# A change to a kernel

A Trainium2 kernel in raw Bass. Each change is traced through the code before it is run; then its result is given, and at the end why.

## The inputs

From the reference program:

~~~python
kernel_name = 'mk_sandwich_d1_jaxref_r2_46a774'
_drawn_inputs = setup_inputs
def setup_inputs(seed: int=0):
    np.random.seed(seed)
    _w = jnp.asarray
    def _L0_attn_setup():
        import jax, jax.numpy as jnp
        import numpy as np
        from jax import lax
        B, T, D, H = (4, 2048, 512, 16)
        d = D // H
        key = jax.random.key(seed)
        k0, k1, k2, k3, k4 = jax.random.split(key, 5)
        s = 1.0 / np.sqrt(D)
        x = jax.random.normal(k0, (B, T, D), dtype=jnp.float32)
        Wv = jax.random.normal(k1, (D, D), dtype=jnp.float32) * s
        Wo = jax.random.normal(k2, (D, D), dtype=jnp.float32) * s
        Wg = jax.random.normal(k3, (H, D), dtype=jnp.float32) * s
        Wb = jax.random.normal(k4, (H, D), dtype=jnp.float32) * s
        return {'x': x, 'Wv': Wv, 'Wo': Wo, 'Wg': Wg, 'Wb': Wb}
    _L0_attn_in = _L0_attn_setup()
    def _L0_ffn_setup():
        import jax, jax.numpy as jnp
        import numpy as np
        LN_EPS = 0.001
        EPS = 1e-05
        QB = 128.0
        def ste_round(x):
            return x + jax.lax.stop_gradient(jnp.round(x) - x)
        key = jax.random.key(seed)
        k1, k2 = jax.random.split(key)
        x = jax.random.normal(k1, (4, 4096, 512), dtype=jnp.float32)
        weight = jax.random.normal(k2, (512, 512), dtype=jnp.float32) * 0.02
        ln_gamma = jnp.ones((512,), dtype=jnp.float32)
        ln_beta = jnp.zeros((512,), dtype=jnp.float32)
        return {'x': x, 'weight': weight, 'ln_gamma': ln_gamma, 'ln_beta': ln_beta}
    _L0_ffn_in = _L0_ffn_setup()
    _d = {'L0_attn_x': _L0_attn_in['x'], 'L0_attn_Wv': _L0_attn_in['Wv'], 'L0_attn_Wo': _L0_attn_in['Wo'], 'L0_attn_Wg': _L0_attn_in['Wg'], 'L0_attn_Wb': _L0_attn_in['Wb'], 'L0_ffn_weight': _L0_ffn_in['weight'], 'L0_ffn_ln_gamma': _L0_ffn_in['ln_gamma'], 'L0_ffn_ln_beta': _L0_ffn_in['ln_beta']}
    _x0 = _d['L0_attn_x']
    _d['L0_attn_x'] = jax.random.normal(jax.random.fold_in(jax.random.key(seed), 1), (4, 4096, 512), dtype=_x0.dtype)
    del _x0
    return _d
def setup_inputs(seed=0):
    import zlib
    import numpy as np
    out = dict(_drawn_inputs(seed))
    spreads = {'L0_ffn_ln_gamma': (1.0, 0.2), 'L0_ffn_ln_beta': (0.0, 0.1)}
    factors = {}
    for name, (base, spread) in spreads.items():
        noise = np.random.default_rng([zlib.crc32(name.encode()), seed]).standard_normal(out[name].shape)
        drawn = base * np.exp(spread * noise) if base else spread * noise
        out[name] = jnp.asarray(drawn.astype(out[name].dtype))
    for name, factor in factors.items():
        out[name] = (out[name] * factor).astype(out[name].dtype)
    return out
~~~

## The kernel

This version passes the check below. Parts that the changes do not touch are left out, as marked.

~~~python
from contextlib import ExitStack
import concourse.bass as bass
from concourse import mybir
ALU = mybir.AluOpType
ACT = mybir.ActivationFunctionType
AX_X = mybir.AxisListType.X
F32 = mybir.dt.float32
F16 = mybir.dt.float16
I32 = mybir.dt.int32
RMAX = bass.bass_isa.ReduceOp.max
RADD = bass.bass_isa.ReduceOp.add
P = 128
B, T, D, H = 4, 4096, 512, 16
HD = D // H
C = P // B
KB = D // P
NT = T // C
BODY = 8
HALF = C // 2
LN_EPS = 1e-5
FFN_LN_EPS = 1e-3
QB, Q_EPS = 128.0, 1e-5
NORM2_MIN = 1e-24
LN_SHIFT = 40
G = 4
NG = NT // G
PARTS3 = ((0, 0), (0, 1), (1, 0))
def setup(nc, io, k):
    with ExitStack() as ctx:
        def sb(name, shape, dt=F32):
            return ctx.enter_context(nc.sbuf_tensor(name, shape, dt))
        def sem(name):
            return ctx.enter_context(nc.semaphore(name))
# ... lines 34 to 48 left out
        banks = [ctx.enter_context(nc.psum_tensor(f"sbank{i}", [P, D], F32)) for i in range(2)]
# ... lines 50 to 58 left out
        def _(sp):
            for n, src in (("v", io["Wv"]), ("o", io["Wo"]), ("f", io["Wf"])):
                sp.dma_start(raw[n][:, :, :], src.rearrange("(k p) n -> p k n", p=P)).then_inc(loaded[n], 16)
            sp.dma_start(raw_g[0:H, :], io["Wb"]).then_inc(loaded["g"], 16)
            sp.dma_start(raw_g[H:2 * H, :], io["Wg"]).then_inc(loaded["g"], 16)
            sp.dma_start(gb_rows[0:KB, :], io["gamma"].rearrange("(k p) -> k p", p=P)).then_inc(loaded["rows"], 16)
            sp.dma_start(gb_rows[KB:2 * KB, :], io["beta"].rearrange("(k p) -> k p", p=P)).then_inc(loaded["rows"], 16)
            for dst, src in ((k["gamma_bc"], io["gamma"]), (k["beta_bc"], io["beta"])):
                sp.dma_start(dst[:, :], src.rearrange("(a n) -> a n", a=1).to_broadcast([P, D])).then_inc(loaded["bc"], 16)
            sp.wait_ge(loaded["bc"], 32)
# ... lines 69 to 173 left out
LAG_LOAD = 12
LAG_STATS = 11
LAG_VAR = 10
LAG_XHAT = 9
LAG_TURN = 9
LAG_NORM = 8
LAG_V = 7
LAG_GRAM = 6
LAG_OUT = -1
LAG_Y = -2
LAG_RES = -3
LAG_STATS2 = -4
LAG_Z = -5
LAG_XN = -6
LAG_MAX = -7
FIRST, LAST = -LAG_LOAD, NT - 1 - LAG_MAX
def attention(nc, io, k):
    with ExitStack() as ctx:
        def sb(name, shape, dt=F32):
            return ctx.enter_context(nc.sbuf_tensor(name, shape, dt))
        def bank(name):
            return ctx.enter_context(nc.psum_tensor(name, [P, D], F32))
        def sem(name):
            return ctx.enter_context(nc.semaphore(name))
        x_in = sb("x_in", [P, 4, D])
        x_res = sb("x_res", [P, 4, D])
# ... lines 200 to 214 left out
        g_exp = sb("g_exp", [P, 2, 2 * H])
        g_den = sb("g_den", [P, 2 * H])
        gates = sb("gates", [P, 8, 2 * H])
        gate = sb("gate", [P, 8, H])
        key = sb("key", [P, 2, D])
        key_t = sb("key_t", [P, 8, H, C])
        key_b = sb("key_b", [P, 8, D])
        b_mask = sb("b_mask", [P, 2, H, C])
        m_t = sb("m_t", [P, 2, H, C])
        sys = sb("sys", [P, 2, C, C])
        prod = sb("prod", [P, 2, HALF * HALF])
        t_t = sb("t_t", [P, 2, 2, H, C])
        rhs = sb("rhs", [P, 2, D])
        err = sb("err", [P, 2, D])
        state = sb("state", [P, 2, D])
        pred = sb("pred", [P, D])
        o_g = sb("o_g", [P, 2, D])
        ot = sb("ot", [P, 2, 2, KB, P], F16)
        y_sum = sb("y_sum", [P, 2])
        y_mean = sb("y_mean", [P, 4, 2])
        y_var = sb("y_var", [P, 2])
        y_sc = sb("y_sc", [P, 2, 4])
        y_n = sb("y_n", [P, 2, D])
        x1 = sb("x1", [P, 4, D])
        z_sum = sb("z_sum", [P, 2])
        z_mean = sb("z_mean", [P, 4, 2])
        z_var = sb("z_var", [P, 2])
        z_sc = sb("z_sc", [P, 2, 5])
        z = sb("z", [P, 2, D])
        xn_g = sb("xn_g", [P, D])
        xn = sb("xn", [P, 2, D])
        ps_xt, ps_ot, ps_v, ps_g = bank("ps_xt"), bank("ps_ot"), bank("ps_v"), bank("ps_g")
        ps_gram, ps_chain, ps_s, ps_y = bank("ps_gram"), bank("ps_chain"), bank("ps_s"), bank("ps_y")
        x_loaded = [sem(f"x_loaded{i}") for i in range(4)]
        res_loaded = [sem(f"res_loaded{i}") for i in range(4)]
        x1_stored = [sem(f"x1_stored{i}") for i in range(4)]
        gate_done = [sem(f"gate_done{i}") for i in range(8)]
        elim_prod = [sem(f"elim_prod{i}") for i in range(2)]
        elim_done = [sem(f"elim_done{i}") for i in range(2)]
        names = """first_gate ln_sums ln_mean ln_var ln_veps ln_rstd ln_scale xhat_done sq_done xt_psum xt_hi xt_lo
            ss_sum ss_done ln_done rn0_done rn_sq rn_half rn_done v_psum g_psum v_done gexp_done gden_done gates_done gate_moved
            key_done keyt_done keyb_done bmask_done gram_psum mt_done
            sys_done diag_done tt_done
            pred_psum rhs_done err_psum err_done s_psum state_done
            pred_done o_done ot_psum ot_hi ot_lo y_psum
            y_sums y_mean y_var y_veps y_rstd y_scale yn_done x1_done
            z_sums z_mean z_var z_gain z_veps z_rstd z_scale z_done z_kept xng_done xn_done max_done""".split()
        s = {n: sem(n) for n in names}
        def spread(a):
            return a.unsqueeze(2).to_broadcast([P, H, HD])
        def heads(a):
            return a.rearrange("p (h e) -> p h e", h=H)
        def on(base, step, lag):
            n = times(base, BODY, step + lag)
            return n, (step + lag) % BODY, not isinstance(n, int) or 0 <= n < NT
        def upto(count):
            return min(count, NT) if isinstance(count, int) else count
        def times(base, many, more):
            return more if base is None else base * many + more
        def wait(eng, semaphore, count):
            if not isinstance(count, int) or count > 0:
                eng.wait_ge(semaphore, count)
        def quads(base, step, lag):
            return times(base, BODY // 4, (step + lag) // 4)
        def eights(base, step, lag):
            return times(base, BODY // 8, (step + lag) // 8)
        def run(eng, step):
            turns = (NT - LAG_LOAD) // BODY
            for j in range(FIRST, BODY):
                step(None, j)
            with eng.Fori(1, turns) as base:
                for i in range(BODY):
                    step(base, i)
            for j in range(turns * BODY, LAST + 1):
                step(None, j)
        def later(l, part):
            def at(ring):
                return xt[:, ring % 4, part, :, :].rearrange("p k (b t) -> p k b t", b=B)
            return (at(l + 3)[:, :, :, C - 1:C], at(l)[:, :, :, 0:C - 1],
                    ps_xt[:, :].rearrange("p (k b t) -> p k b t", k=KB, b=B))
        block = ctx.enter_context(nc.Block())
        def rows(t, base, step, lag):
            return t[:, bass.ds(times(base, BODY * C, (step + lag) * C), C), :]
        def tile(t, ring):
            return t[:, ring, :]
        @block.sync
        def _(sp):
            def step(base, j):
                n, l, live = on(base, j, LAG_LOAD)
                if live:
                    wait(sp, s["xhat_done"], n - 3)
                    wait(sp, s["sq_done"], n - 3)
                    wait(sp, s["ln_sums"], n - 3)
                    sp.dma_start(tile(x_in, l % 4), rows(io["x"], base, j, LAG_LOAD)).then_inc(x_loaded[l % 4], 16)
                n, l, live = on(base, j, LAG_GRAM)
                if live:
                    wait(sp, s["gates_done"], n + 1)
                    sp.dma_start(gate[1:P, l, :], gates[0:P - 1, l, H:2 * H]).then_inc(s["gate_moved"], 16)
                    wait(sp, s["gate_moved"], n * 16 + 16)
                    if isinstance(n, int) and n == 0:
                        sp.wait_ge(s["first_gate"], 1)
                    sp.dma_start(gate[0:P:C, l, :], gates[C - 1:P:C, (l - 1) % 8, H:2 * H]).then_inc(gate_done[l], 16)
                n, l, live = on(base, j, 0)
                if live:
                    wait(sp, s["x1_done"], n - 3)
                    sp.dma_start(tile(x_res, l % 4), rows(io["x"], base, j, 0)).then_inc(res_loaded[l % 4], 16)
                n, l, live = on(base, j, LAG_STATS2)
                if live:
                    wait(sp, s["x1_done"], n + 1)
                    sp.dma_start(k["x1_dram"][bass.ds(n, 1), :, :].rearrange("a p d -> (a p) d"),
                                 x1[:, l % 4, :]).then_inc(x1_stored[l % 4], 16)
# ... lines 326 to 329 left out
        def _(pool):
            pool.memset(state[:, 0, :], 0.0).then_inc(s["state_done"], 1)
            pool.memset(gates[:, BODY - 1, :], 0.0).then_inc(s["first_gate"], 1)
            def step(base, j):
# ... lines 334 to 362 left out
                if live:
                    wait(pool, s["gates_done"], n + 1)
                    wait(pool, s["mt_done"], n - 1)
                    wait(pool, s["s_psum"], n - 7)
                    beta = gates[:, l, 0:H]
                    pool.tensor_tensor(b_mask[:, l % 2, :, :], spread(beta),
                                       k["neg_mask"][:, :].unsqueeze(1).to_broadcast([P, H, C]), ALU.mult).then_inc(s["bmask_done"], 1)
                    pool.tensor_tensor(heads(key_b[:, l, :]), heads(key[:, l % 2, :]), spread(beta),
                                       ALU.mult).then_inc(s["keyb_done"], 1)
                n, l, live = on(base, j, LAG_RES)
                if live:
                    wait(pool, s["y_var"], n + 1)
                    wait(pool, s["yn_done"], n - 1)
                    sc = y_sc[:, l % 2, :]
                    pool.tensor_tensor(sc[:, 2:3], y_var[:, l % 2:l % 2 + 1], k["attn_eps"][:, :], ALU.add).then_inc(s["y_veps"], 1)
                    wait(pool, s["y_veps"], n + 1)
                    pool.tensor_tensor(sc[:, 0:1], sc[:, 2:3], k["neg_half"][:, :], ALU.pow).then_inc(s["y_rstd"], 1)
                    wait(pool, s["y_rstd"], n + 1)
                    pool.tensor_tensor(sc[:, 1:2], y_mean[:, l % 4, 0:1], sc[:, 0:1], ALU.mult).then_inc(s["y_scale"], 1)
                n, l, live = on(base, j, LAG_V)
                if live:
                    wait(pool, s["rn_done"], n + 1)
                    wait(pool, s["keyt_done"], n - 1)
                    wait(pool, s["keyb_done"], n - 1)
                    pool.tensor_tensor(heads(key[:, l % 2, :]), heads(x_hat[:, l % 4, :]), spread(rn[:, l % 2, :]),
                                       ALU.mult).then_inc(s["key_done"], 1)
                n, l, live = on(base, j, LAG_Z)
                if live:
                    wait(pool, s["z_var"], n + 1)
                    wait(pool, s["z_done"], n - 1)
                    sc = z_sc[:, l % 2, :]
                    pool.tensor_tensor(sc[:, 2:3], z_var[:, l % 2:l % 2 + 1], k["z_gain"][:, :], ALU.mult).then_inc(s["z_gain"], 1)
                    wait(pool, s["z_gain"], n + 1)
                    pool.tensor_tensor(sc[:, 3:4], sc[:, 2:3], k["z_eps"][:, :], ALU.add).then_inc(s["z_veps"], 1)
                    wait(pool, s["z_veps"], n + 1)
                    pool.tensor_tensor(sc[:, 0:1], sc[:, 3:4], k["neg_half"][:, :], ALU.pow).then_inc(s["z_rstd"], 1)
                    wait(pool, s["z_rstd"], n + 1)
                    pool.tensor_tensor(sc[:, 1:2], z_mean[:, l % 4, 0:1], sc[:, 0:1], ALU.mult).then_inc(s["z_scale"], 1)
                    wait(pool, s["z_scale"], n + 1)
                    pool.tensor_copy(k["z_scale"][:, bass.ds(n * 2, 2)], sc[:, 0:2]).then_inc(s["z_kept"], 1)
                n, l, live = on(base, j, LAG_XN)
                if live:
                    wait(pool, s["z_done"], n + 1)
                    wait(pool, s["xn_done"], n)
                    pool.tensor_tensor(xn_g[:, :], z[:, l % 2, :], k["gamma_bc"][:, :], ALU.mult).then_inc(s["xng_done"], 1)
                    wait(pool, s["xng_done"], n + 1)
                    wait(pool, s["max_done"], n - 1)
                    pool.tensor_tensor(xn[:, l % 2, :], xn_g[:, :], k["beta_bc"][:, :], ALU.add).then_inc(s["xn_done"], 1)
                n, l, live = on(base, j, LAG_RES)
                if live:
                    wait(pool, s["yn_done"], n + 1)
                    pool.wait_ge(res_loaded[l % 4], quads(base, j, LAG_RES) * 16 + 16)
                    if not isinstance(n, int) or n >= 4:
                        pool.wait_ge(x1_stored[l % 4], quads(base, j, LAG_RES) * 16)
                    wait(pool, s["z_done"], n - 3)
                    pool.tensor_tensor(x1[:, l % 4, :], y_n[:, l % 2, :], x_res[:, l % 4, :], ALU.add).then_inc(s["x1_done"], 1)
                n, l, live = on(base, j, 0)
                if live:
                    wait(pool, s["err_done"], n + 1)
                    wait(pool, s["o_done"], n)
                    pool.tensor_tensor(pred[:, :], val[:, l, :], err[:, l % 2, :], ALU.subtract).then_inc(s["pred_done"], 1)
                    wait(pool, s["pred_done"], n + 1)
# ... lines 425 to 430 left out
        def _(act):
            def step(base, j):
                n, l, live = on(base, j, LAG_RES)
                if live:
                    wait(act, s["y_psum"], n + 1)
                    wait(act, s["y_sums"], n)
                    wait(act, s["y_mean"], n - 1)
                    nc.scalar.activation(unread["y", "sum"][:, :], ps_y[:, :], ACT.Copy,
                                         accum_out=y_sum[:, l % 2:l % 2 + 1]).then_inc(s["y_sums"], 1)
                n, l, live = on(base, j, LAG_STATS2)
                if live:
# ... lines 442 to 475 left out
                if live:
                    wait(act, s["ln_scale"], n + 1)
                    act.wait_ge(x_loaded[l % 4], quads(base, j, LAG_XHAT) * 16 + 16)
                    wait(act, s["xt_psum"], n - 3)
                    wait(act, s["key_done"], n - 3)
                    sc = ln_sc[:, l % 2, :]
                    nc.scalar.activation(x_hat[:, l % 4, :], x_in[:, l % 4, :], ACT.Identity,
                                         scale=sc[:, 0:1], bias=sc[:, 1:2]).then_inc(s["xhat_done"], 1)
                    wait(act, s["ss_sum"], n - 1)
                    nc.scalar.activation(x_sq[:, l % 2, :], x_in[:, l % 4, :], ACT.Square,
                                         scale=sc[:, 0:1], bias=sc[:, 1:2]).then_inc(s["sq_done"], 1)
                n, l, live = on(base, j, LAG_NORM)
                if live:
                    wait(act, s["ss_done"], n + 1)
                    wait(act, s["rn0_done"], n)
                    nc.scalar.activation(ss_ln[:, :], ss[:, l % 2, :], ACT.Ln, scale=float(2 ** LN_SHIFT)).then_inc(s["ln_done"], 1)
                    wait(act, s["ln_done"], n + 1)
                    wait(act, s["rn_done"], n - 1)
                    nc.scalar.activation(rn0[:, l % 2, :], ss_ln[:, :], ACT.Exp, scale=-0.5,
                                         bias=k["rn_bias"][:, 0:1]).then_inc(s["rn0_done"], 1)
                n, l, live = on(base, j, LAG_RES)
                if live:
                    wait(act, s["y_scale"], n + 1)
                    wait(act, s["x1_done"], n - 1)
                    sc = y_sc[:, l % 2, :]
                    nc.scalar.activation(y_n[:, l % 2, :], ps_y[:, :], ACT.Identity,
                                         scale=sc[:, 0:1], bias=sc[:, 1:2]).then_inc(s["yn_done"], 1)
                n, l, live = on(base, j, LAG_Z)
                if live:
                    wait(act, s["z_scale"], n + 1)
                    wait(act, s["xng_done"], n - 1)
                    wait(act, s["x1_done"], n + 1)
                    sc = z_sc[:, l % 2, :]
                    nc.scalar.activation(z[:, l % 2, :], x1[:, l % 4, :], ACT.Identity,
                                         scale=sc[:, 0:1], bias=sc[:, 1:2]).then_inc(s["z_done"], 1)
                n, l, live = on(base, j, LAG_V)
                if live:
                    wait(act, s["v_psum"], n + 1)
                    wait(act, s["o_done"], n - 7)
                    wait(act, s["rhs_done"], n - 7)
                    nc.scalar.activation(val[:, l, :], ps_v[:, :], ACT.Copy).then_inc(s["v_done"], 1)
                n, l, live = on(base, j, 0)
                if live:
# ... lines 519 to 549 left out
        def _(dve):
            def pair(base, j, ahead):
                q = j // 2 + ahead
                return times(base, BODY // 2, q), base is not None or 0 <= q < NT // 2, q % 2, times(base, BODY // 4, q // 2)
            def systems(base, j):
                q, live, r, _ = pair(base, j, 2)
                if live and j % 2 == 0:
                    wait(dve, s["mt_done"], q * 2 + 2)
                    wait(dve, s["tt_done"], q - 1)
                    dve.transpose(sys[:, r, :, :], m_t[:, :, :, :].rearrange("p a h i -> p i (a h)")).then_inc(s["sys_done"], 1)
            def diagonal(base, j):
                q, live, r, _ = pair(base, j, 2)
                if live and j % 2 == 0:
                    dve.wait_ge(s["sys_done"], q + 1)
                    flat = sys[:, r, :, :].rearrange("p i k -> p (i k)")
                    dve.memset(flat[:, 0:C * C:C + 1], 1.0).then_inc(s["diag_done"], 1)
            def solve(base, j, part):
                lo, hi = (1, 8) if j % 2 == 0 else (8, HALF)
                mine = range(lo + (hi - lo) * part // 3, lo + (hi - lo) * (part + 1) // 3)
                for c in mine:
                    old, young = (pair(base, j, 1), c + HALF - 1), (pair(base, j, 2), c)
                    for (q, live, r, before), c in (old, young):
                        if not live:
                            continue
                        shape = [P, C - 1 - c, c]
                        tmp = prod[:, r, 0:(C - 1 - c) * c].rearrange("p (i k) -> p i k", k=c)
                        if c == 1:
                            dve.wait_ge(s["diag_done"], q + 1)
                        else:
                            dve.wait_ge(elim_done[r], before * (C - 2) + (c - 1))
                        dve.tensor_tensor(tmp, sys[:, r, c + 1:C, c:c + 1].to_broadcast(shape),
                                          sys[:, r, c:c + 1, 0:c].to_broadcast(shape), ALU.mult).then_inc(elim_prod[r], 1)
                    for (q, live, r, before), c in (old, young):
                        if not live:
                            continue
                        dst = sys[:, r, c + 1:C, 0:c]
                        tmp = prod[:, r, 0:(C - 1 - c) * c].rearrange("p (i k) -> p i k", k=c)
                        dve.wait_ge(elim_prod[r], before * (C - 2) + c)
                        dve.tensor_tensor(dst, dst, tmp, ALU.add).then_inc(elim_done[r], 1)
            def solved(base, j):
                q, live, r, before = pair(base, j, 1)
                if live and j % 2 == 1:
                    dve.wait_ge(elim_done[r], before * (C - 2) + (C - 2))
                    wait(dve, s["err_psum"], q * 2 - 2)
                    dve.transpose(t_t[:, r, :, :, :].rearrange("p a h i -> p i (a h)"), sys[:, r, :, :]).then_inc(s["tt_done"], 1)
            def step(base, j):
                n, l, live = on(base, j, LAG_GRAM)
                if live:
                    wait(dve, s["key_done"], n + 1)
                    wait(dve, s["pred_psum"], n - 7)
                    wait(dve, s["gram_psum"], n - 7)
                    dve.transpose(key_t[:, l, :, :], heads(key[:, l % 2, :])).then_inc(s["keyt_done"], 1)
                n, l, live = on(base, j, 0)
                if live:
                    wait(dve, s["pred_psum"], n + 1)
                    wait(dve, s["v_done"], n + 1)
                    wait(dve, s["err_psum"], n - 1)
                    dve.tensor_tensor(rhs[:, l % 2, :], val[:, l, :], ps_chain[:, :], ALU.subtract).then_inc(s["rhs_done"], 1)
# ... lines 608 to 617 left out
                if k_live:
                    wait(dve, s["sq_done"], m + 1)
                    wait(dve, s["ss_done"], m)
                    dve.tensor_reduce(ss_raw[:, :], heads(x_sq[:, k_l % 2, :]), AX_X, ALU.add).then_inc(s["ss_sum"], 1)
                if live:
                    wait(dve, s["rn_sq"], n + 1)
# ... lines 624 to 626 left out
                if k_live:
                    wait(dve, s["ss_sum"], m + 1)
                    wait(dve, s["ln_done"], m - 1)
                    wait(dve, s["rn_half"], m - 1)
                    dve.tensor_scalar(ss[:, k_l % 2, :], ss_raw[:, :], NORM2_MIN, None, ALU.max).then_inc(s["ss_done"], 1)
                if live:
                    wait(dve, s["rn_half"], n + 1)
                    wait(dve, s["key_done"], n - 1)
                    dve.scalar_tensor_tensor(out=rn[:, l % 2, :], in0=t[:, 1, :], scalar=1.5, in1=y,
                                             op0=ALU.add, op1=ALU.mult).then_inc(s["rn_done"], 1)
                solve(base, j, 1)
                o, o_l, o_live = on(base, j, LAG_OUT)
                if o_live:
                    wait(dve, s["ot_hi"], o + 1)
                    wait(dve, s["y_psum"], o - 1)
                    dve.tensor_tensor(ot[:, o_l % 2, 1, :, :].rearrange("p k t -> p (k t)"), ps_ot[:, :],
                                      ot[:, o_l % 2, 0, :, :].rearrange("p k t -> p (k t)"), ALU.subtract).then_inc(s["ot_lo"], 1)
                n, l, live = on(base, j, LAG_TURN)
                if live:
                    wait(dve, s["xt_hi"], n + 1)
                    wait(dve, s["g_psum"], n - 3)
                    (last_hi, most_hi, src), (last, most, _) = later(l, 0), later(l, 1)
                    dve.tensor_tensor(last, src[:, :, :, 0:1], last_hi, ALU.subtract)
                    dve.tensor_tensor(most, src[:, :, :, 1:C], most_hi, ALU.subtract).then_inc(s["xt_lo"], 1)
                n, l, live = on(base, j, LAG_V)
                if live:
                    wait(dve, s["gexp_done"], n + 1)
                    wait(dve, s["gates_done"], n)
                    dve.tensor_scalar(g_den[:, :], g_exp[:, l % 2, :], 1.0, None, ALU.add).then_inc(s["gden_done"], 1)
                m, m_l, m_live = on(base, j, LAG_GRAM)
                if m_live:
                    wait(dve, s["gram_psum"], m + 1)
                    wait(dve, s["bmask_done"], m + 1)
                    wait(dve, s["sys_done"], times(base, BODY // 2, (j + LAG_GRAM) // 2))
                    flat = m_t[:, m_l % 2, :, :].rearrange("p h i -> p (h i)")
                    dve.tensor_tensor(flat, ps_gram[:, :], b_mask[:, m_l % 2, :, :].rearrange("p h i -> p (h i)"),
                                      ALU.mult).then_inc(s["mt_done"], 1)
                if live:
                    wait(dve, s["gden_done"], n + 1)
                    wait(dve, gate_done[(l + 1) % 8], eights(base, j, LAG_V + 1) * 16)
                    wait(dve, s["keyb_done"], n - 7)
                    wait(dve, s["o_done"], n - 7)
                    dve.reciprocal(gates[:, l, :], g_den[:, :]).then_inc(s["gates_done"], 1)
                solve(base, j, 2)
                n, l, live = on(base, j, LAG_MAX)
                if live:
                    wait(dve, s["xn_done"], n + 1)
                    dve.tensor_reduce(k["row_max"][:, bass.ds(n, 1)], xn[:, l % 2, :], AX_X, ALU.max,
                                      apply_absolute_value=True).then_inc(s["max_done"], 1)
                solved(base, j)
            run(dve, step)
        @block.tensor
        def _(pe):
            def blocks():
                for h in range(H):
                    for b in range(B):
                        yield h, slice(C * b, C * b + C), slice(HD * h, HD * h + HD)
            def chain_ready(base, j):
                n, l, live = on(base, j, 0)
                if live:
                    wait(pe, s["state_done"], n + 1)
                    wait(pe, s["keyt_done"], n + 1)
            def error_ready(base, j):
                n, l, live = on(base, j, 0)
                if live:
                    wait(pe, s["tt_done"], times(base, BODY // 2, j // 2 + 1))
                    wait(pe, s["rhs_done"], n + 1)
            def gram_ready(base, j):
                n, l, live = on(base, j, LAG_GRAM)
                if live:
                    wait(pe, s["mt_done"], n)
                    wait(pe, s["keyt_done"], n + 1)
            def update_ready(base, j):
                n, l, live = on(base, j, 0)
                if live:
                    wait(pe, s["keyb_done"], n + 1)
                    wait(pe, s["err_done"], n + 1)
            def project(out, lhs, weights, steps):
                for i in steps:
                    kb, (a, w) = i // 3, PARTS3[i % 3]
                    last = pe.matmul(out, lhs[:, a, kb, :], weights[:, w, kb, :], start=(i == 0), stop=(i == 3 * KB - 1))
                return last
            WHOLE = 3 * KB
            PART = WHOLE // 2
            def step(base, j):
# ... lines 712 to 727 left out
                if live:
                    for h, q, e in blocks():
                        last = pe.matmul(ps_gram[q, e], key_t[q, l, h, :], key_t[q, l, h, :], start=True, stop=True)
                    last.then_inc(s["gram_psum"], 1)
                if v_live:
                    project(ps_v[:, :], xt[:, v_l % 4], k["wv"], range(PART, WHOLE - 1))
                error_ready(base, j)
                if v_live:
                    project(ps_v[:, :], xt[:, v_l % 4], k["wv"], range(WHOLE - 1, WHOLE)).then_inc(s["v_psum"], 1)
                n, l, live = on(base, j, 0)
                if live:
# ... lines 739 to 744 left out
                    wait(pe, s["o_done"], n + 1)
                    for kb in range(KB):
                        last = pe.transpose(ps_ot[:, P * kb:P * kb + P], o_g[:, l % 2, P * kb:P * kb + P], k["ident"][:, :])
                    last.then_inc(s["ot_psum"], 1)
                n, l, live = on(base, j, LAG_TURN)
                if live:
                    wait(pe, s["xt_lo"], n)
                    wait(pe, s["xhat_done"], n + 1)
                    for kb in range(KB):
                        last = pe.transpose(ps_xt[:, P * kb:P * kb + P], x_hat[:, l % 4, P * kb:P * kb + P], k["ident"][:, :])
                    last.then_inc(s["xt_psum"], 1)
                if v_live:
                    wait(pe, s["gexp_done"], v)
                    project(ps_g[:, 0:2 * H], xt[:, v_l % 4], k["wgb"], range(WHOLE)).then_inc(s["g_psum"], 1)
                y, y_l, y_live = on(base, j, LAG_Y)
                if y_live:
                    wait(pe, s["yn_done"], y)
                    wait(pe, s["ot_lo"], y + 1)
                    project(ps_y[:, :], ot[:, y_l % 2], k["wo"], range(PART - 1))
                update_ready(base, j)
                if y_live:
                    project(ps_y[:, :], ot[:, y_l % 2], k["wo"], range(PART - 1, PART))
                n, l, live = on(base, j, 0)
# ... lines 768 to 772 left out
                if y_live:
                    project(ps_y[:, :], ot[:, y_l % 2], k["wo"], range(PART, WHOLE - 1))
                    chain_ready(base, j + 1)
                    project(ps_y[:, :], ot[:, y_l % 2], k["wo"], range(WHOLE - 1, WHOLE)).then_inc(s["y_psum"], 1)
            run(pe, step)
FLAG_LOAD = 5
FLAG_Z = 3
FLAG_T = 2
FLAG_CLIP = 1
FBODY = 8
def feed_forward(nc, io, k):
    with ExitStack() as ctx:
        def sb(name, shape, dt=F32):
            return ctx.enter_context(nc.sbuf_tensor(name, shape, dt))
        def sem(name):
            return ctx.enter_context(nc.semaphore(name))
# ... lines 789 to 797 left out
        x1 = sb("f_x1", [P, FBODY, G, D])
        sc = sb("f_sc", [P, 2, G, 2])
# ... lines 800 to 810 left out
        ps_z = [ctx.enter_context(nc.psum_tensor(f"ps_z{i}", [P, G * P], F32)) for i in range(KB)]
        ps_f = [ctx.enter_context(nc.psum_tensor(f"ps_f{i}", [P, D], F32)) for i in range(G)]
# ... lines 813 to 817 left out
        def run(eng, step):
            for j in range(-FLAG_LOAD, FBODY):
                step(None, j)
            with eng.Fori(1, NG // FBODY - 1) as base:
                for i in range(FBODY):
                    step(base, i)
            for j in range(NG - FBODY, NG + 1):
                step(None, j)
        def on(base, step, lag):
            g = step + lag if base is None else base * FBODY + (step + lag)
            return g, (step + lag) % FBODY, not isinstance(g, int) or 0 <= g < NG
        def wait(eng, semaphore, count):
            if not isinstance(count, int) or count > 0:
                eng.wait_ge(semaphore, count)
# ... lines 832 to 834 left out
            def step(base, j):
                g, r, live = on(base, j, FLAG_LOAD)
                if live:
                    wait(sp, s["f_res"], (g - (FBODY - 1)) * G)
                    sp.dma_start(x1[:, r, :, :], k["x1_dram"][bass.ds(g * G, G), :, :].rearrange("g p d -> p g d"))\
                      .then_inc(loaded[r], 16)
                g, r, live = on(base, j, -1)
                if live:
                    sp.wait_ge(s["f_res"], g * G + G)
                    for b in range(B):
                        dst = io["out"][b, bass.ds(g * G * C, G * C), :].rearrange("(g t) d -> t g d", g=G)
                        sp.dma_start(dst, res[C * b:C * b + C, r % 2, :, :]).then_inc(stored[r % 2], 16)
# ... lines 847 to 875 left out
            def step(base, j):
                half(base, j, -1, 1)
                half(base, j, 0, 0)
# ... lines 879 to 882 left out
            def inputs(base, j, blocks):
                g, r, live = on(base, j, FLAG_T)
                for kb in blocks if live else ():
                    act.wait_ge(s["f_zt"], g * KB + (kb + 1))
                    if kb == 0:
                        wait(act, s["f_clip"], g)
                    nc.scalar.activation(u[:, kb, :], ps_z[kb][:, :], ACT.Identity, scale=gb[:, kb:kb + 1],
                                         bias=gb[:, KB + kb:KB + kb + 1]).then_inc(s["f_u"], 1)
            def outputs(base, j, lag, q):
                g, r, live = on(base, j, lag)
                for i in (2 * q, 2 * q + 1) if live else ():
                    if i == 2 * q:
                        act.wait_ge(s["f_ysc"], g * 2 + (q + 1))
                    wait(act, s["f_res"], (g - 1) * G + (i + 1))
                    nc.scalar.activation(yn[:, i, :], ps_f[i][:, :], ACT.Identity, scale=ysc[:, r % 2, i, 0:1],
                                         bias=ysc[:, r % 2, i, 1:2]).then_inc(s["f_yn"], 1)
            def step(base, j):
                outputs(base, j, -1, 1)
                g, r, live = on(base, j, FLAG_CLIP)
                if live:
                    act.wait_ge(s["f_clip"], g + 1)
                    wait(act, s["f_y"], (g - 1) * G)
                    nc.scalar.activation(xq[:, r % 2, 0, :, :], uc[:, :, :], ACT.Copy).then_inc(s["f_hi"], 1)
                inputs(base, j, (0, 1))
                outputs(base, j, 0, 0)
                inputs(base, j, (2, 3))
# ... lines 909 to 911 left out
            dve.tensor_reduce(top[:, :], k["row_max"][:, :], AX_X, ALU.max).then_inc(s["f_rowtop"], 1)
# ... lines 913 to 925 left out
            def sums(base, j, lag, i):
                g, r, live = on(base, j, lag)
                if live:
                    dve.wait_ge(s["f_y"], g * G + (i + 1))
                    wait(dve, s["f_ysc"], g * 2 - 2)
                    wait(dve, s["f_stats"], (g - 1) * G + (i + 1))
                    dve.bn_stats(raw[:, i, :], ps_f[i][:, :]).then_inc(s["f_sums"], 1)
            def summed(base, j, lag, i):
                g, r, live = on(base, j, lag)
                if live:
                    dve.wait_ge(s["f_sums"], g * G + (i + 1))
            def stats(base, j, lag, i):
                g, r, live = on(base, j, lag)
                if live:
                    dve.bn_aggr(mv[:, r % 2, i, :], raw[:, i, :]).then_inc(s["f_stats"], 1)
            def norm(base, j, tiles):
                g, r, live = on(base, j, FLAG_Z)
                for i in tiles if live else ():
                    if i == 0:
                        dve.wait_ge(loaded[r], (g - r) * (16 // FBODY) + 16)
                        wait(dve, s["f_zt"], (g - 1) * KB)
                        dve.wait_ge(s["f_sc"], g + 1)
                    dve.tensor_scalar(z[:, r % 2, i, :], x1[:, r, i, :], sc[:, r % 2, i, 0:1], sc[:, r % 2, i, 1:2],
                                      ALU.mult, ALU.add).then_inc(s["f_z"], 1)
            def step(base, j):
                sums(base, j, -1, 3)
                summed(base, j, -1, 3)
                g, r, live = on(base, j, FLAG_Z)
                if live:
                    wait(dve, s["f_z"], (g - 1) * G)
                    dve.tensor_copy(sc[:, r % 2, :, :].rearrange("p g c -> p (g c)"),
                                    k["z_scale"][:, bass.ds(g * (2 * G), 2 * G)]).then_inc(s["f_sc"], 1)
                stats(base, j, -1, 2)
                stats(base, j, -1, 3)
                g, r, live = on(base, j, FLAG_CLIP)
                if live:
                    dve.wait_ge(s["f_u"], g * KB + KB)
                    wait(dve, s["f_lo"], g)
                    wait(dve, s["f_hi"], g)
                    dve.tensor_scalar(uc[:, :, :], u[:, :, :], QB - Q_EPS, -(QB - Q_EPS), ALU.min, ALU.max).then_inc(s["f_clip"], 1)
                sums(base, j, 0, 0)
                norm(base, j, (0, 1, 2))
                sums(base, j, 0, 1)
                summed(base, j, 0, 1)
                norm(base, j, (3,))
                stats(base, j, 0, 0)
                stats(base, j, 0, 1)
                if live:
                    dve.wait_ge(s["f_hi"], g + 1)
                    wait(dve, s["f_y"], (g - 1) * G)
                    dve.tensor_tensor(xq[:, r % 2, 1, :, :], uc[:, :, :], xq[:, r % 2, 0, :, :], ALU.subtract).then_inc(s["f_lo"], 1)
                sums(base, j, 0, 2)
# ... lines 978 to 980 left out
            def turn(base, j, kb):
                g, r, live = on(base, j, FLAG_T)
                if live:
                    if kb == 0:
                        pe.wait_ge(s["f_z"], g * G + G)
                    wait(pe, s["f_u"], (g - 1) * KB + (kb + 1))
                    for i in range(G):
                        last = pe.transpose(ps_z[kb][:, P * i:P * i + P], z[:, r % 2, i, P * kb:P * kb + P], k["ident"][:, :])
                    last.then_inc(s["f_zt"], 1)
            def step(base, j):
                g, r, live = on(base, j, 0)
                for i in range(G):
                    if live:
                        if i == 0:
                            pe.wait_ge(s["f_lo"], g + 1)
                        wait(pe, s["f_yn"], (g - 1) * G + (i + 1))
                        for m in range(2 * KB):
                            kb, a = m // 2, m % 2
                            last = pe.matmul(ps_f[i][:, :], xq[:, r % 2, a, kb, P * i:P * i + P], k["wq"][:, kb, :],
                                             start=(m == 0), stop=(m == 2 * KB - 1))
                        last.then_inc(s["f_y"], 1)
                    turn(base, j, i)
            run(pe, step)
def build(nc, x, Wv, Wo, Wg, Wb, Wf, gamma, beta, out):
    io = dict(x=x, Wv=Wv, Wo=Wo, Wg=Wg, Wb=Wb, Wf=Wf, gamma=gamma, beta=beta, out=out)
    with ExitStack() as ctx:
        def sb(name, shape, dt=F32):
            return ctx.enter_context(nc.sbuf_tensor(name, shape, dt))
        k = dict(
# ... lines 1010 to 1017 left out
            row_max=sb("row_max", [P, NT]),
            x1_dram=nc.dram_tensor("x1_scratch", (NT, P, D), F32).ap(),
# ... lines 1020 to 1023 left out
_INS = ["L0_attn_x", "L0_attn_Wv", "L0_attn_Wo", "L0_attn_Wg", "L0_attn_Wb", "L0_ffn_weight", "L0_ffn_ln_gamma", "L0_ffn_ln_beta"]
def kernel(**inputs):
# ... lines 1026 to 1031 left out
    for name in _INS:
        a = _np.ascontiguousarray(inputs[name])
        arrays[f"in_{name}"] = a
        args.append(nc.dram_tensor(f"in_{name}", a.shape, _mybir.dt.from_np(a.dtype), kind="ExternalInput").ap())
    out = nc.dram_tensor("out_0", (B, T, D), F32, kind="ExternalOutput").ap()
# ... lines 1037 to 1040 left out
~~~

## The check

Each version is built for the chip and then run in the instruction-level simulator with its race detector on. The run must end, and the outputs must be finite and agree with the reference within bounds. A version can fail by a data race, a semaphore race, a deadlock, NaN or inf, wrong values, a read of memory that it has not written, or a refusal by the build. The simulator fills memory that was never written with NaN and refuses most reads of bytes that still belong to an earlier tile.

## Change 1, to the kernel above

~~~diff
--- before.py
+++ after.py
@@ -222,7 +222,6 @@
         b_mask = sb("b_mask", [P, 2, H, C])
         m_t = sb("m_t", [P, 2, H, C])
         sys = sb("sys", [P, 2, C, C])
-        prod = sb("prod", [P, 2, HALF * HALF])
         t_t = sb("t_t", [P, 2, 2, H, C])
         rhs = sb("rhs", [P, 2, D])
         err = sb("err", [P, 2, D])
@@ -234,7 +233,7 @@
         y_mean = sb("y_mean", [P, 4, 2])
         y_var = sb("y_var", [P, 2])
         y_sc = sb("y_sc", [P, 2, 4])
-        y_n = sb("y_n", [P, 2, D])
+        x_shift = sb("x_shift", [P, 2, D])
         x1 = sb("x1", [P, 4, D])
         z_sum = sb("z_sum", [P, 2])
         z_mean = sb("z_mean", [P, 4, 2])
@@ -243,8 +242,11 @@
         z = sb("z", [P, 2, D])
         xn_g = sb("xn_g", [P, D])
         xn = sb("xn", [P, 2, D])
-        ps_xt, ps_ot, ps_v, ps_g = bank("ps_xt"), bank("ps_ot"), bank("ps_v"), bank("ps_g")
+        ps_elim, ps_ot, ps_v, ps_g = bank("ps_elim"), bank("ps_ot"), bank("ps_v"), bank("ps_g")
         ps_gram, ps_chain, ps_s, ps_y = bank("ps_gram"), bank("ps_chain"), bank("ps_s"), bank("ps_y")
+        ps_xt = ps_gram
+        most = (HALF - 1) * HALF
+        prod = ps_elim[:, 0:2 * most].rearrange("p (r n) -> p r n", r=2)
         x_loaded = [sem(f"x_loaded{i}") for i in range(4)]
         res_loaded = [sem(f"res_loaded{i}") for i in range(4)]
         x1_stored = [sem(f"x1_stored{i}") for i in range(4)]
@@ -257,7 +259,7 @@
             sys_done diag_done tt_done
             pred_psum rhs_done err_psum err_done s_psum state_done
             pred_done o_done ot_psum ot_hi ot_lo y_psum
-            y_sums y_mean y_var y_veps y_rstd y_scale yn_done x1_done
+            y_sums y_mean y_var y_veps y_rstd y_scale shift_done x1_done
             z_sums z_mean z_var z_gain z_veps z_rstd z_scale z_done z_kept xng_done xn_done max_done""".split()
         s = {n: sem(n) for n in names}
         def spread(a):
@@ -372,7 +374,7 @@
                 n, l, live = on(base, j, LAG_RES)
                 if live:
                     wait(pool, s["y_var"], n + 1)
-                    wait(pool, s["yn_done"], n - 1)
+                    wait(pool, s["x1_done"], n - 1)
                     sc = y_sc[:, l % 2, :]
                     pool.tensor_tensor(sc[:, 2:3], y_var[:, l % 2:l % 2 + 1], k["attn_eps"][:, :], ALU.add).then_inc(s["y_veps"], 1)
                     wait(pool, s["y_veps"], n + 1)
@@ -408,14 +410,6 @@
                     wait(pool, s["xng_done"], n + 1)
                     wait(pool, s["max_done"], n - 1)
                     pool.tensor_tensor(xn[:, l % 2, :], xn_g[:, :], k["beta_bc"][:, :], ALU.add).then_inc(s["xn_done"], 1)
-                n, l, live = on(base, j, LAG_RES)
-                if live:
-                    wait(pool, s["yn_done"], n + 1)
-                    pool.wait_ge(res_loaded[l % 4], quads(base, j, LAG_RES) * 16 + 16)
-                    if not isinstance(n, int) or n >= 4:
-                        pool.wait_ge(x1_stored[l % 4], quads(base, j, LAG_RES) * 16)
-                    wait(pool, s["z_done"], n - 3)
-                    pool.tensor_tensor(x1[:, l % 4, :], y_n[:, l % 2, :], x_res[:, l % 4, :], ALU.add).then_inc(s["x1_done"], 1)
                 n, l, live = on(base, j, 0)
                 if live:
                     wait(pool, s["err_done"], n + 1)
@@ -495,11 +489,11 @@
                                          bias=k["rn_bias"][:, 0:1]).then_inc(s["rn0_done"], 1)
                 n, l, live = on(base, j, LAG_RES)
                 if live:
+                    act.wait_ge(res_loaded[l % 4], quads(base, j, LAG_RES) * 16 + 16)
+                    wait(act, s["x1_done"], n - 1)
                     wait(act, s["y_scale"], n + 1)
-                    wait(act, s["x1_done"], n - 1)
-                    sc = y_sc[:, l % 2, :]
-                    nc.scalar.activation(y_n[:, l % 2, :], ps_y[:, :], ACT.Identity,
-                                         scale=sc[:, 0:1], bias=sc[:, 1:2]).then_inc(s["yn_done"], 1)
+                    nc.scalar.activation(x_shift[:, l % 2, :], x_res[:, l % 4, :], ACT.Identity,
+                                         bias=y_sc[:, l % 2, 1:2]).then_inc(s["shift_done"], 1)
                 n, l, live = on(base, j, LAG_Z)
                 if live:
                     wait(act, s["z_scale"], n + 1)
@@ -593,12 +587,6 @@
                     wait(dve, s["err_psum"], q * 2 - 2)
                     dve.transpose(t_t[:, r, :, :, :].rearrange("p a h i -> p i (a h)"), sys[:, r, :, :]).then_inc(s["tt_done"], 1)
             def step(base, j):
-                n, l, live = on(base, j, LAG_GRAM)
-                if live:
-                    wait(dve, s["key_done"], n + 1)
-                    wait(dve, s["pred_psum"], n - 7)
-                    wait(dve, s["gram_psum"], n - 7)
-                    dve.transpose(key_t[:, l, :, :], heads(key[:, l % 2, :])).then_inc(s["keyt_done"], 1)
                 n, l, live = on(base, j, 0)
                 if live:
                     wait(dve, s["pred_psum"], n + 1)
@@ -634,25 +622,6 @@
                     wait(dve, s["key_done"], n - 1)
                     dve.scalar_tensor_tensor(out=rn[:, l % 2, :], in0=t[:, 1, :], scalar=1.5, in1=y,
                                              op0=ALU.add, op1=ALU.mult).then_inc(s["rn_done"], 1)
-                solve(base, j, 1)
-                o, o_l, o_live = on(base, j, LAG_OUT)
-                if o_live:
-                    wait(dve, s["ot_hi"], o + 1)
-                    wait(dve, s["y_psum"], o - 1)
-                    dve.tensor_tensor(ot[:, o_l % 2, 1, :, :].rearrange("p k t -> p (k t)"), ps_ot[:, :],
-                                      ot[:, o_l % 2, 0, :, :].rearrange("p k t -> p (k t)"), ALU.subtract).then_inc(s["ot_lo"], 1)
-                n, l, live = on(base, j, LAG_TURN)
-                if live:
-                    wait(dve, s["xt_hi"], n + 1)
-                    wait(dve, s["g_psum"], n - 3)
-                    (last_hi, most_hi, src), (last, most, _) = later(l, 0), later(l, 1)
-                    dve.tensor_tensor(last, src[:, :, :, 0:1], last_hi, ALU.subtract)
-                    dve.tensor_tensor(most, src[:, :, :, 1:C], most_hi, ALU.subtract).then_inc(s["xt_lo"], 1)
-                n, l, live = on(base, j, LAG_V)
-                if live:
-                    wait(dve, s["gexp_done"], n + 1)
-                    wait(dve, s["gates_done"], n)
-                    dve.tensor_scalar(g_den[:, :], g_exp[:, l % 2, :], 1.0, None, ALU.add).then_inc(s["gden_done"], 1)
                 m, m_l, m_live = on(base, j, LAG_GRAM)
                 if m_live:
                     wait(dve, s["gram_psum"], m + 1)
@@ -661,6 +630,44 @@
                     flat = m_t[:, m_l % 2, :, :].rearrange("p h i -> p (h i)")
                     dve.tensor_tensor(flat, ps_gram[:, :], b_mask[:, m_l % 2, :, :].rearrange("p h i -> p (h i)"),
                                       ALU.mult).then_inc(s["mt_done"], 1)
+                n, l, live = on(base, j, LAG_RES)
+                if live:
+                    wait(dve, s["z_done"], n - 3)
+                    if not isinstance(n, int) or n >= 4:
+                        dve.wait_ge(x1_stored[l % 4], quads(base, j, LAG_RES) * 16)
+                    wait(dve, s["shift_done"], n + 1)
+                    dve.scalar_tensor_tensor(out=x1[:, l % 4, :], in0=ps_y[:, :], scalar=y_sc[:, l % 2, 0:1], in1=x_shift[:, l % 2, :],
+                                             op0=ALU.mult, op1=ALU.add).then_inc(s["x1_done"], 1)
+                solve(base, j, 1)
+                n, l, live = on(base, j, LAG_MAX)
+                if live:
+                    wait(dve, s["xn_done"], n + 1)
+                    dve.tensor_reduce(k["row_max"][:, bass.ds(n, 1)], xn[:, l % 2, :], AX_X, ALU.max,
+                                      apply_absolute_value=True).then_inc(s["max_done"], 1)
+                o, o_l, o_live = on(base, j, LAG_OUT)
+                if o_live:
+                    wait(dve, s["ot_hi"], o + 1)
+                    wait(dve, s["y_psum"], o - 1)
+                    dve.tensor_tensor(ot[:, o_l % 2, 1, :, :].rearrange("p k t -> p (k t)"), ps_ot[:, :],
+                                      ot[:, o_l % 2, 0, :, :].rearrange("p k t -> p (k t)"), ALU.subtract).then_inc(s["ot_lo"], 1)
+                n, l, live = on(base, j, LAG_TURN)
+                if live:
+                    wait(dve, s["xt_hi"], n + 1)
+                    wait(dve, s["g_psum"], n - 3)
+                    (last_hi, most_hi, src), (last, most, _) = later(l, 0), later(l, 1)
+                    dve.tensor_tensor(last, src[:, :, :, 0:1], last_hi, ALU.subtract)
+                    dve.tensor_tensor(most, src[:, :, :, 1:C], most_hi, ALU.subtract).then_inc(s["xt_lo"], 1)
+                n, l, live = on(base, j, LAG_V)
+                if live:
+                    wait(dve, s["key_done"], n + 1)
+                    wait(dve, s["pred_psum"], n - 7)
+                    wait(dve, s["gram_psum"], n - 7)
+                    dve.transpose(key_t[:, l, :, :], heads(key[:, l % 2, :])).then_inc(s["keyt_done"], 1)
+                n, l, live = on(base, j, LAG_V)
+                if live:
+                    wait(dve, s["gexp_done"], n + 1)
+                    wait(dve, s["gates_done"], n)
+                    dve.tensor_scalar(g_den[:, :], g_exp[:, l % 2, :], 1.0, None, ALU.add).then_inc(s["gden_done"], 1)
                 if live:
                     wait(dve, s["gden_done"], n + 1)
                     wait(dve, gate_done[(l + 1) % 8], eights(base, j, LAG_V + 1) * 16)
@@ -668,11 +675,6 @@
                     wait(dve, s["o_done"], n - 7)
                     dve.reciprocal(gates[:, l, :], g_den[:, :]).then_inc(s["gates_done"], 1)
                 solve(base, j, 2)
-                n, l, live = on(base, j, LAG_MAX)
-                if live:
-                    wait(dve, s["xn_done"], n + 1)
-                    dve.tensor_reduce(k["row_max"][:, bass.ds(n, 1)], xn[:, l % 2, :], AX_X, ALU.max,
-                                      apply_absolute_value=True).then_inc(s["max_done"], 1)
                 solved(base, j)
             run(dve, step)
         @block.tensor
@@ -694,7 +696,7 @@
             def gram_ready(base, j):
                 n, l, live = on(base, j, LAG_GRAM)
                 if live:
-                    wait(pe, s["mt_done"], n)
+                    wait(pe, s["xt_lo"], upto(times(base, BODY, j + LAG_TURN)))
                     wait(pe, s["keyt_done"], n + 1)
             def update_ready(base, j):
                 n, l, live = on(base, j, 0)
@@ -748,7 +750,9 @@
                     last.then_inc(s["ot_psum"], 1)
                 n, l, live = on(base, j, LAG_TURN)
                 if live:
-                    wait(pe, s["xt_lo"], n)
+                    wait(pe, s["mt_done"], upto(times(base, BODY, j + LAG_GRAM + 1)))
+                    if not on(base, j, LAG_GRAM)[2]:
+                        wait(pe, s["xt_lo"], n)
                     wait(pe, s["xhat_done"], n + 1)
                     for kb in range(KB):
                         last = pe.transpose(ps_xt[:, P * kb:P * kb + P], x_hat[:, l % 4, P * kb:P * kb + P], k["ident"][:, :])
@@ -758,7 +762,7 @@
                     project(ps_g[:, 0:2 * H], xt[:, v_l % 4], k["wgb"], range(WHOLE)).then_inc(s["g_psum"], 1)
                 y, y_l, y_live = on(base, j, LAG_Y)
                 if y_live:
-                    wait(pe, s["yn_done"], y)
+                    wait(pe, s["x1_done"], y)
                     wait(pe, s["ot_lo"], y + 1)
                     project(ps_y[:, :], ot[:, y_l % 2], k["wo"], range(PART - 1))
                 update_ready(base, j)
~~~

### Trace

1. Hunks.
- SBUF `prod` removed; `y_n` becomes `x_shift` [P,2,D].
- Bank `ps_xt` becomes `ps_elim`; `ps_xt = ps_gram`; `prod` is a view of `ps_elim`, [P,2,240].
- Semaphore `yn_done` becomes `shift_done`.
- Pool: the `y_sc` writer waits `x1_done` n-1; the `x1` add is removed with four waits.
- ACT: writes `x_shift = x_res + bias`, waits `res_loaded`, `x1_done`, `y_scale`.
- DVE: the `key_t` transpose moves from LAG_GRAM to LAG_V; the `m_t` block moves earlier; a new `scalar_tensor_tensor` writes `x1` from `ps_y`; `row_max` moves earlier.
- PE: `gram_ready` waits `xt_lo` instead of `mt_done`; the `ps_xt` transposes wait `mt_done`; the `ps_y` projection waits `x1_done`.
Partly left out: `step` of pool, act, dve and pe; their unseen lines are not guessed.

2. `prod` size. C=32, HALF=16, `most` = 240. Use is `(C - 1 - c) * c` for c = 1..30: c=15 gives 16·15=240, c=16 gives 15·16=240, c=30 gives 30. The old 256 was slack. Two rings take 480 of 512 fp32 columns. Banks stay at eight. The `most` assigned inside the DVE `step` is local there and does not disturb the view.

3. `prod` legality. The product writes fp32 to PSUM from two SBUF inputs; the add reads `dst` from SBUF and `tmp` from PSUM. The Trainium skill (PSUM — Partial Sum Buffer) allows VectorE 4-byte writes to PSUM and at most one PSUM tensor input. Both hold, also for the new `x1` instruction (`ps_y` in PSUM, `x_shift` and the pointer scalar in SBUF). Only DVE touches `ps_elim`. Read after write: `dve.wait_ge(elim_prod[r], before * (C - 2) + c)`. Rewrite after read: `elim_done[r] >= before*30 + (c-1)`; for c=1, `diag_done >= q+1` follows `sys_done`, which follows `tt_done >= q-1`, which follows the final `elim_done` of pair q-2 on the same ring. The chain is complete.

4. Shared bank, in step j: gram of tile j+6 (PE write), `m_t` (DVE read), transposes of tile j+9 (PE write), `xt_hi` copy (unprinted producer), `xt_lo` (DVE read). Is each pair ordered?
- Gram waits `xt_lo >= j+9`: tile j+8, step j-1, whose reads waited `xt_hi`. Both subtractions run on VectorE, with the increment on the second, as before.
- `m_t` waits `gram_psum >= m+1`.
- Transposes wait `mt_done >= j+7`: tile j+6, this step.
- Step -9: gram tile -3 is dead, `mt_done` count -2 is skipped, `xt_lo` count 0 is skipped. Steps -8, -7: fallback `xt_lo >= 1`, `>= 2`. Step -6: gram 0 waits `xt_lo >= 3`, transposes of tile 3 wait `mt_done >= 1`.
- Middle, base=5, i=2 (step 42): gram 48 waits `xt_lo >= 51`; transposes of 51 wait `mt_done >= 49`.
- End: turns = 116//8 = 14, tail starts at 112. The last turn is step 118 (tile 127); steps 119..121 ask 128, 129, 130, capped at 128 by `upto`, which is reached.
Every printed access of the bank is chained.

5. Removed `wait(pe, mt_done, n)` in `gram_ready`. Does gram n overwrite what `m_t` n-1 is reading? While the turn is live, PE waited `mt_done >= j+6` in step j-1 before the transposes. In the tail the turn is dead from step 119. Gram 125 (step 119): PE waited `mt_done >= 125` in step 118, covering tile 124. Gram 126 (step 120): it needs `mt_done >= 126`, the read of tile 125 in DVE step 119. PE's last direct wait was 125. The direct edge is missing for tiles 126 and 127, so indirect edges decide.

6. Indirect edges for gram 126. It waits `keyt_done >= 127`: the transpose of tile 126, now at LAG_V, in DVE step 119 (119+7), placed after the `m_t` block of tile 125 of the same step. Between them stand semaphore waits on DVE's own later instructions: `solve(base, j, 1)` at j=119 has pair 60 live and waits `elim_prod[r]` after products issued behind `m_t`. The PSUM page states that the VectorE queue is strict FIFO and that engine-attached increments fire on completion. PE also waited `ot_lo >= y+1` in step 119 only for tile 117 (DVE step 118), which gives nothing. The `keyt_done` edge therefore carries the order. Gram 127 (step 121) waits `keyt_done >= 128`, DVE step 120, after `m_t` of tile 126. Closed on that edge; it rests on in-order VectorE execution, where a write-after-read behind a later instruction's completion is covered.

7. Moved `key_t` transpose. Tile n=j+7 waits `key_done >= n+1` from pool step j, which waits `rn_done >= n+1`. The `rn` block's lag is in unprinted lines; it is printed ahead of the transpose, and waits `key_done >= n-1` only. Pool waits `keyt_done >= n-1`, two steps old. Slot l of 8 is reused from tile n-8 = j-1: `pred_psum >= n-7 = j` comes from PE step j-1. Satisfiable. `key_b` on pool and the transpose both only read `key`.

8. Cycle search within step j. Order on DVE: `rhs`, `m_t`, `x1`, `row_max`, `ot_lo`, `xt_lo`, `key_t`, gates.
- `m_t` needs gram j+6 (early PE) and `bmask_done`, which needs `gates_done` from DVE step j-1. `sys_done >= (j+6)//2` is produced by `systems` at step 2·((j+6)//2)-6: j for even j. The call site of `systems` is unprinted; its own wait `mt_done >= j+6` is met by step j-1, so it must sit in lines 608 to 626 or before, since the printed remainder holds no call. It precedes `m_t`.
- `x1` of tile j-3 needs `shift_done` from ACT step j. ACT before it: `xhat` (ahead tiles), Ln needing `ss_done` (DVE, printed before `m_t`), `y_scale` from pool step j, which precedes the `key` block. No printed dependence on later DVE work.
- PE `ps_y` tile j-2 waits `x1_done >= j-2`: tile j-3, DVE step j, ahead of `ot_lo`. It needs nothing from PE later than `y_psum` of step j-1.
- `row_max` tile j-7 needs `xn_done` from pool step j-1.
- `xt_lo` needs the transposes, which need `mt_done`, earlier on DVE.
- Pool `key` precedes nothing that DVE needs before `rn`.
No printed cycle.

9. New `x1` path. The value is `ps_y·rstd + (x_res + y_mean·rstd)`, equal to the old sum up to rounding. The four removed waits reappear: `res_loaded` on ACT, `x1_stored` and `z_done` on DVE, `yn_done` as `shift_done`. `y_sc[0:1]`: `shift_done` follows `y_scale`, which follows `y_rstd`. `y_sc` and `x_shift` slot reuse: `x1_done >= n-1` covers tile n-2. `x_res` reload waits `x1_done >= n-3`, which follows the shift of n-4. ACT reads of `ps_y` end with `y_var`, upstream of `y_scale`, so DVE reads the bank alone, and PE rewrites only after `x1_done`.

10. Weighing. No certain fault is found. The riskiest access is the gram write into `ps_gram` for tiles 126 and 127, closed only by `wait(pe, s["keyt_done"], n + 1)`. A cycle through unprinted lines is the next risk. The forecast is a pass.

Verdict before the run: it passes the check (chance of passing: 66 in 100).

### Result

The version passed the check.

## Why change 1 passed

A near version failed with a data race:

~~~text
PsumBankConflict: PSUM bank conflict (core 0): PE WRITE(ps_g) and the earlier DVE WRITE(ps_g) both use PSUM bank 3, partitions 0-31, and nothing orders them: the earlier instruction is DVE instruction #70 and engine PE is only synchronized with DVE instructions through #67.
Prior Instruction I-4937 : DVE TensorTensor wait:S[diag_done]>=1 out=[dt.float32@ps_g_set+32:[[512, 128], [1, 30]]] in=[dt.float32@sys_set+65:[[2048, 128], [32, 30]], dt.float32@sys_set+32:[[2048, 128], [0, 30], [1, 1]]] op=AluOpType.mult  update:S[elim_prod0]++1
[cut]
~~~

From that version to this one (the hunks that bear on the fault; 3 others are left out):

~~~diff
--- before.py
+++ after.py
@@ -243,8 +243,9 @@
         xn_g = sb("xn_g", [P, D])
         xn = sb("xn", [P, 2, D])
-        ps_xt, ps_ot, ps_v, ps_g = bank("ps_xt"), bank("ps_ot"), bank("ps_v"), bank("ps_g")
+        ps_elim, ps_ot, ps_v, ps_g = bank("ps_elim"), bank("ps_ot"), bank("ps_v"), bank("ps_g")
         ps_gram, ps_chain, ps_s, ps_y = bank("ps_gram"), bank("ps_chain"), bank("ps_s"), bank("ps_y")
+        ps_xt = ps_gram
         most = (HALF - 1) * HALF
-        prod = ps_g[:, 2 * H:2 * H + 2 * most].rearrange("p (r n) -> p r n", r=2)
+        prod = ps_elim[:, 0:2 * most].rearrange("p (r n) -> p r n", r=2)
         x_loaded = [sem(f"x_loaded{i}") for i in range(4)]
         res_loaded = [sem(f"res_loaded{i}") for i in range(4)]
@@ -663,4 +631,42 @@
                     dve.tensor_tensor(flat, ps_gram[:, :], b_mask[:, m_l % 2, :, :].rearrange("p h i -> p (h i)"),
                                       ALU.mult).then_inc(s["mt_done"], 1)
+                n, l, live = on(base, j, LAG_RES)
+                if live:
+                    wait(dve, s["z_done"], n - 3)
+                    if not isinstance(n, int) or n >= 4:
+                        dve.wait_ge(x1_stored[l % 4], quads(base, j, LAG_RES) * 16)
+                    wait(dve, s["shift_done"], n + 1)
+                    dve.scalar_tensor_tensor(out=x1[:, l % 4, :], in0=ps_y[:, :], scalar=y_sc[:, l % 2, 0:1], in1=x_shift[:, l % 2, :],
+                                             op0=ALU.mult, op1=ALU.add).then_inc(s["x1_done"], 1)
+                solve(base, j, 1)
+                n, l, live = on(base, j, LAG_MAX)
+                if live:
+                    wait(dve, s["xn_done"], n + 1)
+                    dve.tensor_reduce(k["row_max"][:, bass.ds(n, 1)], xn[:, l % 2, :], AX_X, ALU.max,
+                                      apply_absolute_value=True).then_inc(s["max_done"], 1)
+                o, o_l, o_live = on(base, j, LAG_OUT)
+                if o_live:
+                    wait(dve, s["ot_hi"], o + 1)
+                    wait(dve, s["y_psum"], o - 1)
+                    dve.tensor_tensor(ot[:, o_l % 2, 1, :, :].rearrange("p k t -> p (k t)"), ps_ot[:, :],
+                                      ot[:, o_l % 2, 0, :, :].rearrange("p k t -> p (k t)"), ALU.subtract).then_inc(s["ot_lo"], 1)
+                n, l, live = on(base, j, LAG_TURN)
+                if live:
+                    wait(dve, s["xt_hi"], n + 1)
+                    wait(dve, s["g_psum"], n - 3)
+                    (last_hi, most_hi, src), (last, most, _) = later(l, 0), later(l, 1)
+                    dve.tensor_tensor(last, src[:, :, :, 0:1], last_hi, ALU.subtract)
+                    dve.tensor_tensor(most, src[:, :, :, 1:C], most_hi, ALU.subtract).then_inc(s["xt_lo"], 1)
+                n, l, live = on(base, j, LAG_V)
+                if live:
+                    wait(dve, s["key_done"], n + 1)
+                    wait(dve, s["pred_psum"], n - 7)
+                    wait(dve, s["gram_psum"], n - 7)
+                    dve.transpose(key_t[:, l, :, :], heads(key[:, l % 2, :])).then_inc(s["keyt_done"], 1)
+                n, l, live = on(base, j, LAG_V)
+                if live:
+                    wait(dve, s["gexp_done"], n + 1)
+                    wait(dve, s["gates_done"], n)
+                    dve.tensor_scalar(g_den[:, :], g_exp[:, l % 2, :], 1.0, None, ALU.add).then_inc(s["gden_done"], 1)
                 if live:
                     wait(dve, s["gden_done"], n + 1)
@@ -696,5 +697,5 @@
                 n, l, live = on(base, j, LAG_GRAM)
                 if live:
-                    wait(pe, s["mt_done"], n)
+                    wait(pe, s["xt_lo"], upto(times(base, BODY, j + LAG_TURN)))
                     wait(pe, s["keyt_done"], n + 1)
             def update_ready(base, j):
@@ -750,5 +751,7 @@
                 n, l, live = on(base, j, LAG_TURN)
                 if live:
-                    wait(pe, s["xt_lo"], n)
+                    wait(pe, s["mt_done"], upto(times(base, BODY, j + LAG_GRAM + 1)))
+                    if not on(base, j, LAG_GRAM)[2]:
+                        wait(pe, s["xt_lo"], n)
                     wait(pe, s["xhat_done"], n + 1)
                     for kb in range(KB):
~~~

The riskiest place is the PSUM home of `prod`, which VectorE writes throughout `solve`. The Trainium skill (PSUM — Partial Sum Buffer) gives the rule: two engines on one bank × quadrant at once collide even on disjoint columns, so guarding goes by bank. The message applies the same rule.

The near version put `prod` at `ps_g[:, 2 * H:2 * H + 2 * most]`, columns 32 to 511. I-4937 is the c=1 product: offset `+32`, 30 elements, wait `diag_done>=1`. The PE write is likely `project(ps_g[:, 0:2 * H], ...)`. Its columns are disjoint from `prod`, but the bank is the same, and PE was synchronized only through DVE #67, short of #70. In the original kernel `prod` lay in SBUF.

`prod = ps_elim[:, 0:2 * most]` gives VectorE a bank that no other printed engine touches. The price is `ps_xt = ps_gram`. The gram now waits on `xt_lo` up to j+9, and the transposes wait on `mt_done` up to j+7, or also on `xt_lo` while the gram is dead. For grams 126 and 127 the transposes have ended. There `keyt_done` and `x1_done`, both raised behind the `m_t` read on VectorE, give the order. The version was not run on a chip.

The trace in hindsight. Steps 3 and 4 decided it: `ps_elim` is VectorE's alone, and the shared bank is chained.

Step 10, "closed only by `wait(pe, s["keyt_done"], n + 1)`", is false. In step 119 PE also waits `x1_done >= 117`, raised by tile 116 in DVE step 119 right after `m_t` of tile 125. Step 120 does the same with 118 for gram 127.

Step 7, "waits `key_done >= n-1` only", is false: the `rn` block also waits `rn_half >= n+1`.

Step 8, "It needs nothing from PE later than `y_psum` of step j-1", holds for the data of `x1` alone. On VectorE's queue `x1` stands behind `m_t`, which waits for the gram of PE step j; that gram is printed ahead of the `x1_done` wait in the same PE step, so it makes no cycle.

Steps 4 (`xt_hi`), 8 (call site of `systems`) and 9 (ACT's last read of `ps_y`) rested on left-out lines. The pass settles the deadlock doubt and the tail order in the simulator.

To carry over. When a VectorE scratch buffer moves into PSUM, list every engine that touches the whole bank, because disjoint columns give no protection. When two names share a bank, run the writer-reader chain through the first and last trips, where one of the users is dead.
